# A change to a kernel

A Trainium2 kernel in raw Bass. Each change is traced through the code before it is run; then its result is given, and at the end why.

## The inputs

The reference program's inputs, by name, type and shape:

~~~text
x: float32 [8, 256, 144]
cond_1152: float32 [8, 144]
L0_cond_w_mod: float32 [144, 864]
L0_cond_b_mod: float32 [864]
L0_cond_w_qkv: float32 [144, 432]
L0_cond_b_qkv: float32 [432]
L0_cond_g_q: float32 [9]
L0_cond_g_k: float32 [9]
L0_cond_w_proj: float32 [144, 144]
L0_cond_b_proj: float32 [144]
L0_cond_w1: float32 [144, 576]
L0_cond_b1: float32 [576]
L0_cond_w2: float32 [576, 144]
L0_cond_b2: float32 [144]
~~~

## The kernel

This version passes the check below. Parts that the changes do not touch are left out, as marked.

~~~python
from contextlib import ExitStack
import concourse.bass as bass
from concourse import mybir
F32 = mybir.dt.float32
F16 = mybir.dt.float16
I32 = mybir.dt.int32
ACT = mybir.ActivationFunctionType
ALU = mybir.AluOpType
AX = mybir.AxisListType
ds = bass.ds
B, N, H = 8, 256, 144
NH, HD = 16, 9
MLP = 4 * H
P = 128
I = N // P
QKV = 3 * H
EPS = 1e-6
JG = 4
SLOT = 32
NC = 4
CW = H // NC
KR = 3 * CW + 2
HT = H // 2
FT = 120
NF = 5
FW = [FT, FT, FT, FT, MLP - 4 * FT]
U = 8
XS, WS = 2.0 ** 4, 2.0 ** 8
QS = 2.0 ** 12
UNSCALE = 1.0 / (XS * WS)
# ... lines 31 to 37 stand in the diff
    def after(self, b, name):
# ... lines 39 to 45 stand in the diff
        self.act = Steps(sem(tag + "_act"), "sq raw ln y0")
        self.pe = Steps(sem(tag + "_pe"), "kT qT")
        self.qkv = Steps(sem(tag + "_qkv"), "qkv")
        self.xpe = Steps(sem(tag + "_xpe"), "xT")
class Stats:
    def __init__(self, sem, tag, tiles):
        self.tiles = tiles
        self.of = slice(tiles.start, tiles.stop)
        self.bn = sem(tag + "_bn")
        self.act = Steps(sem(tag + "_ln"), "ln y0")
        self.root = Steps(sem(tag + "_root"), "n1 n2 rstd")
def build(nc, x, cT, w_mod, b_mod, w_qkv, g_q, g_k, w_proj, b_proj, w1, w2, b2, ident, lo_rows, out):
    with ExitStack() as ctx:
        def sb(name, shape, dt=F32):
            return ctx.enter_context(nc.sbuf_tensor(name, shape, dt))
        def sem(name):
            return ctx.enter_context(nc.semaphore(name))
        id32 = sb("id32", [P, P])
        id16 = sb("id16", [P, P], F16)
        lo_row = sb("lo_row", [KR, 1])
# ... lines 66 to 74 stand in the diff
        gqk = sb("gqk", [P, 2, HD])
        gp = sb("gp", [P, HD])
        gneg = sb("gneg", [P, HD])
        gabs = sb("gabs", [P, HD])
        gmax = sb("gmax", [P, 1])
        gsafe = sb("gsafe", [P, 1])
        ginv = sb("ginv", [P, 1])
        gbc = sb("gbc", [P, NH, HD])
        escale = sb("escale", [P, 1])
        flagf = sb("flagf", [P, 1])
        flag = sb("flag", [P, 1], I32)
        wq_m = sb("wq_m", [KR, NC, 2 * NH])
        wq_h = sb("wq_h", [KR, NC, QKV], F16)
        wq = sb("wq", [KR, NC, QKV], F16)
        w1s = sb("w1s", [KR, NC, MLP], F16)
        w2_sb = sb("w2_sb", [FT, NF, H])
        wp_sb = sb("wp_sb", [HT + 1, 2, H])
        xall = sb("xall", [P, B, I * H])
        bst = sb("bst", [P, B * I, 6])
        mv = sb("mv", [P, B * I, 2])
        ly = sb("ly", [P, B * I])
        y0 = sb("y0", [P, B * I])
        nt = sb("nt", [P, B * I])
        rstd = sb("rstd", [P, B * I])
        z = sb("z", [P, I, H])
        xa = sb("xa", [P, I, H])
        xm = sb("xm", [P, I, H])
# ... lines 102 to 104 left out
        ssum = sb("ssum", [P, I * 2 * NH])
        qly = sb("qly", [P, I * 2 * NH])
        qy0 = sb("qy0", [P, I * 2 * NH])
        qnt = sb("qnt", [P, I * 2 * NH])
        qrs = sb("qrs", [P, I * 2 * NH])
# ... lines 110 to 113 left out
        qst = sb("qst", [P, I * NH, SLOT], F16)
        kst = sb("kst", [P, I * NH, SLOT], F16)
        v = [sb(f"v{i}", [P, I, NH, SLOT]) for i in range(2)]
        kT = [sb(f"kT{i}", [P, JG, N], F16) for i in range(2)]
        qT = [sb(f"qT{i}", [P, JG, N], F16) for i in range(2)]
        shift = sb("shift", [P, B, I * NH * 3], F16)
        rmax = sb("rmax", [P, I * NH])
        sres = sb("sres", [P, I * NH])
# ... lines 122 to 128 stand in the diff
        o_ch = sb("o_ch", [HT + 1, 2, N])
        xt = sb("xt", [P, I, H])
        NB = B // 2
        T = 2 * I
# ... lines 133 to 141 left out
        wq_f = z2s[0:KR].rearrange("p a t c -> p (a t c)").rearrange("p (c n) -> p c n", c=NC)
        zst = sb("zst", [P, T * NC, P], F16)
        late = sb("late", [P, 2 * (NF * T * P + NC * T * P // 2 + T * H) + T * H])
        at = 0
        hT, zT, yo = [], [], []
        for i in range(2):
            hT.append(late[0:FT, at:at + NF * T * P].rearrange("p (f n) -> p f n", f=NF))
            at += NF * T * P
            zT.append(late[0:KR, at:at + NC * T * P // 2].bitcast(F16).rearrange("p (c n) -> p c n", c=NC))
            at += NC * T * P // 2
# ... lines 152 to 155 left out
        w1_f = late[0:KR, at // 2:at // 2 + NC * MLP].rearrange("p (c n) -> p c n", c=NC)
        w1_h = late[0:KR, at - NC * MLP // 2:at].bitcast(F16).rearrange("p (c n) -> p c n", c=NC)
        ps_s = ctx.enter_context(nc.psum_tensor("ps_s", [P, 4, 512], F32))
        ps_o = ctx.enter_context(nc.psum_tensor("ps_o", [P, 2, 512], F32))
        ps_x = ctx.enter_context(nc.psum_tensor("ps_x", [P, 2, 512], F32))
# ... lines 161 to 180 stand in the diff
        gen_dve = Steps(sem("gen_dve"), "s0 hi r1 mid r2 lo")
        prep = Prep(sem, "prep")
        v_in = sem("v_in")
        scored = sem("scored")
# ... lines 185 to 187 left out
        post_pe = Steps(sem("post_pe"), "otok och proj")
        post_dve = Steps(sem("post_dve"), "rden o och")
        res_dve = Steps(sem("res_dve"), "x1 bn0 bn1")
# ... lines 191 to 194 left out
        ln2_z = Steps(sem("ln2_z"), "z0 z1 z2 z3")
        ln2_mod = Steps(sem("ln2_mod"), "za zm")
        ln2_parts = Steps(sem("ln2_parts"), "zhi zlo")
        ln2_T = Steps(sem("ln2_T"), "zT0 zT1")
        stat2 = sem("stat2")
        root_dve = Steps(sem("root_dve"), "n1 n2 rstd")
        root_act = Steps(sem("root_act"), "ln y0")
        root_pool = sem("root_pool")
        ln2_pe = Steps(sem("ln2_pe"), "zT0 zT1")
# ... lines 204 to 206 left out
        fin_dve = Steps(sem("fin_dve"), "yg0 yo0 yg1 yo1")
        stored = [sem(f"stored{i}") for i in range(2)]
        block = ctx.enter_context(nc.Block())
        def xb(b):
            return xall[:, ds(b, 1), :].rearrange("p o (i c) -> p (o i) c", i=I)
        def proj_bank(n):
            return ps_o[:, 0, :] if n < B - 2 else ps_x[:, 1, :]
        def mb(b, k):
            return mbc[:, ds(b, 1), k * H:(k + 1) * H].broadcast_to([P, I, H])
        def is_later(b, S=prep):
            return S is prep and (not isinstance(b, int) or b > 0)
        def two_before(b):
            return not isinstance(b, int) or b > 1
        def needs_max(eng):
            eng.wait_ge(set_dve.sem, set_dve.after(0, "flag"))
            return eng.value_load(flag[0:1, 0:1], min_val=0, max_val=1)
# ... lines 223 to 241 stand in the diff
            for k in range(NB - 1):
                sp.wait_ge(fin_dve.sem, fin_dve.after(k, "yo1"))
                sp.dma_start(out[2 * k:2 * k + 2].rearrange("b (p i) c -> p b (i c)", i=I),
                             yo[k % 2]).then_inc(stored[k % 2], 16)
            for n in range(2):
                sp.wait_ge(fin_dve.sem, fin_dve.after(NB - 1, f"yo{n}"))
                sp.dma_start(out[B - 2 + n].rearrange("(p i) c -> p (i c)", i=I),
                             yo[(NB - 1) % 2][:, n, :]).then_inc(stored[(NB - 1) % 2], 16)
            sp.wait_ge(stored[0], 16 * (NB // 2))
            sp.wait_ge(stored[1], 16 * (NB // 2 + 1))
        @block.gpsimd
        def _(pool):
# ... lines 254 to 259 left out
            nc.gpsimd.memset(xst[:, :, 3 * CW:KR], XS).then_inc(ones_set, 1)
            nc.gpsimd.memset(zst[:, :, 3 * CW:KR], XS).then_inc(ones_set, 1)
            nc.gpsimd.memset(kst[:, :, 3 * HD:3 * HD + 3], QS).then_inc(ones_set, 1)
            for i in range(2):
# ... lines 264 to 292 stand in the diff
                nc.gpsimd.tensor_copy(qst[:, :, 3 * HD:3 * HD + 3],
                                      shift[:, ds(b, 1), :].rearrange("p o (t s) -> p (o t) s", s=3)
                                      ).then_inc(S.gain.sem, 1)
                pool.wait_ge(S.dve.sem, S.dve.after(b, "qn"))
                if is_later(b, S):
                    pool.wait_ge(S.dve.sem, S.dve.after(b - 1, "qlo"))
                nc.gpsimd.tensor_tensor(qg[:], qn[:], gbc[:].rearrange("p (o h) d -> p o (h d)", o=1)
                                        .broadcast_to([P, I, H]), ALU.mult).then_inc(S.gain.sem, 1)
            def v_slots(b, par):
                pool.wait_ge(prep.act.sem, prep.act.after(b, "raw"))
                if two_before(b):
# ... lines 304 to 313 stand in the diff
                    standardise(b, pre)
                    modulate(b, pre)
# ... lines 316 to 323 stand in the diff
            v_slots(0, 0)
            gains(0, prep)
            pool.wait_ge(rest_stats.root.sem, rest_stats.root.after(0, "rstd"))
            standardise(2, prep)
            modulate(2, prep)
            def iteration(n, par, norms=True):
                v_slots(n + 1, 1 - par)
                gains(n + 1, prep)
                if norms:
# ... lines 333 to 340 stand in the diff
                iteration(it * 2 + 1, 1)
            iteration(B - 4, 0)
            iteration(B - 3, 1, norms=False)
            iteration(B - 2, 0, norms=False)
            pool.wait_ge(ld_w1, 16)
            nc.gpsimd.tensor_scalar(w1_h, w1_f, WS, lo_row[:, 0:1], ALU.mult, ALU.mult).then_inc(w1_made, 1)
            def by_batch(t):
                return t.rearrange("p (b i) c -> p b i c", i=I)
# ... lines 349 to 354 stand in the diff
                nc.gpsimd.tensor_tensor(by_batch(z2a), by_batch(z2), m2(k, A2), ALU.mult).then_inc(ln2_mod.sem, 1)
                pool.wait_ge(ln2_mod.sem, ln2_mod.after(k, "za"))
                if k:
                    pool.wait_ge(ln2_parts.sem, ln2_parts.after(k - 1, "zlo"))
                nc.gpsimd.tensor_tensor(by_batch(z2m), by_batch(z2a), m2(k, B2), ALU.add).then_inc(ln2_mod.sem, 1)
# ... lines 360 to 363 left out
            nc.gpsimd.tensor_scalar(ly2[:, EARLY:], mv2[:, EARLY:, 1], EPS, None, ALU.add).then_inc(root_pool, 1)
# ... lines 365 to 367 left out
        @block.scalar
        def _(act):
            act.dma_start(gqk[:, 0, :], g_q.rearrange("(o c) -> o c", o=1).broadcast_to([P, HD])).then_inc(ld_g, 16)
            act.dma_start(gqk[:, 1, :], g_k.rearrange("(o c) -> o c", o=1).broadcast_to([P, HD])).then_inc(ld_g, 16)
# ... lines 372 to 378 stand in the diff
                nc.scalar.activation(ly[:, S.of], mv[:, S.of, 1], ACT.Ln, bias=eps[:, 0:1]).then_inc(S.act.sem, 1)
# ... lines 380 to 385 stand in the diff
                    act.wait_ge(S.dve.sem, S.dve.after(b - 1, "ssum"))
                nc.scalar.activation(sq[:], ps_x[:, :, 0:2 * H], ACT.Square, scale=UNSCALE / 3.0).then_inc(S.act.sem, 1)
            def raw_out(b, S):
                if is_later(b, S):
                    act.wait_ge(S.dve.sem, S.dve.after(b - 1, "qn"))
                    act.wait_ge(v_in, b)
                nc.scalar.activation(raw[:], ps_x[:, :, 0:QKV], ACT.Copy).then_inc(S.act.sem, 1)
            def roots(b, S):
                act.wait_ge(S.dve.sem, S.dve.after(b, "ssum"))
                nc.scalar.activation(qly[:], ssum[:], ACT.Ln, bias=eps[:, 0:1]).then_inc(S.act.sem, 1)
                act.wait_ge(S.act.sem, S.act.after(b, "ln"))
                if is_later(b, S):
                    act.wait_ge(S.dve.sem, S.dve.after(b - 1, "rstd"))
                nc.scalar.activation(qy0[:], qly[:], ACT.Exp, scale=-0.5).then_inc(S.act.sem, 1)
# ... lines 400 to 410 left out
            x_roots(rest_stats)
            def exponentials(n, u):
                act.wait_ge(scored, n * U + u + 1)
                if is_later(n) or u >= NP:
                    act.wait_ge(summed, n * U + (u - NP + 1))
                nc.scalar.activation(pT[u % NP].rearrange("p g n -> p (g n)"),
                                     ps_s[:, 2 * (u % 2):2 * (u % 2) + 2, :].rearrange("p a n -> p (a n)"),
                                     ACT.Exp, scale=escale[:, 0:1]).then_inc(exped, 1)
            def output(n, pair, par):
                act.wait_ge(summed, n * U + 4 * (pair + 1))
                nc.scalar.activation(oT[par][:, 2 * pair:2 * pair + 2, :].rearrange("p j n -> p (j n)"), ps_o[:, 1, :],
                                     ACT.Copy).then_inc(o_out, 1)
            def early_roots():
                act.wait_ge(stat2, EARLY)
                nc.scalar.activation(ly2[:, 0:EARLY], mv2[:, 0:EARLY, 1], ACT.Ln, bias=eps[:, 0:1]).then_inc(root_act.sem, 1)
                act.wait_ge(root_act.sem, root_act.after(0, "ln"))
# ... lines 427 to 432 stand in the diff
                if not first:
# ... lines 434 to 440 stand in the diff
                    early_roots()
                exponentials(n, 4)
                output(n, 0, par)
                exponentials(n, 5)
                exponentials(n, 6)
                exponentials(n, 7)
            iteration(0, 0, first=True)
# ... lines 448 to 455 left out
            for k in range(NB):
                for f in range(NF):
# ... lines 458 to 460 left out
                    nc.scalar.activation(hT[k % 2][0:FW[f], f, :], ps_s[0:FW[f], (NF * k + f) % 4, :],
                                         ACT.Gelu_apprx_tanh, scale=UNSCALE).then_inc(gelued, 1)
        @block.vector
        def _(dve):
            D = set_dve
# ... lines 466 to 479 stand in the diff
            nc.vector.tensor_scalar(gneg[:], gp[:], -1.0, None, ALU.mult).then_inc(D.sem, 1)
            done("gneg")
            nc.vector.tensor_tensor(gabs[:], gp[:], gneg[:], ALU.max).then_inc(D.sem, 1)
            done("gabs")
            nc.vector.tensor_reduce(gmax[:], gabs[:], AX.X, ALU.max).then_inc(D.sem, 1)
            done("gmax")
            nc.vector.tensor_scalar(gsafe[:], gmax[:], 1e-30, None, ALU.max).then_inc(D.sem, 1)
            done("gsafe")
            nc.vector.reciprocal(ginv[:], gsafe[:]).then_inc(D.sem, 1)
            done("ginv")
            nc.vector.tensor_scalar(gbc[:], gp[:].unsqueeze(1).broadcast_to([P, NH, HD]), ginv[:, 0:1], None,
                                    ALU.mult).then_inc(D.sem, 1)
            nc.vector.tensor_scalar(escale[:], gsafe[:], 1.0 / (3.0 * QS * QS), None, ALU.mult).then_inc(D.sem, 1)
# ... lines 493 to 536 stand in the diff
                slots = xst[:, :, 0:3 * CW].rearrange("p t (s w) -> p t s w", w=CW)
                if not is_later(b, S):
                    dve.wait_ge(ones_set, 6)
                nc.vector.tensor_copy(slots[:, :, 0:3:2, :], xc.unsqueeze(2).broadcast_to([P, I * NC, 2, CW])
                                      ).then_inc(S.x.sem, 1)
                dve.wait_ge(S.x.sem, S.x.after(b, "xhi"))
                nc.vector.tensor_tensor(slots[:, :, 1, :], xc, slots[:, :, 0, :], ALU.subtract).then_inc(S.x.sem, 1)
            def xT_out(b, S, bank=x_bank):
                dve.wait_ge(S.xpe.sem, S.xpe.after(b, "xT"))
                if is_later(b, S):
                    dve.wait_ge(S.qkv.sem, S.qkv.after(b - 1, "qkv"))
                nc.vector.tensor_copy(xT[:], bank[0:KR]).then_inc(S.x.sem, 1)
            def sums(b, S):
                dve.wait_ge(S.act.sem, S.act.after(b, "sq"))
                nc.vector.tensor_reduce(ssum[:], sq[:].rearrange("p i (h d) -> p (i h) d", d=HD), AX.X, ALU.add
                                        ).then_inc(S.dve.sem, 1)
            def norm_qk(b, S):
                dve.wait_ge(S.act.sem, S.act.after(b, "y0"))
                newton(nc, dve, S.dve, b, qnt[:], qy0[:], ssum[:], qrs[:])
                dve.wait_ge(S.dve.sem, S.dve.after(b, "rstd"))
# ... lines 557 to 564 left out
            def split_k(b, S):
# ... lines 566 to 573 left out
                nc.vector.tensor_tensor(slots[:, :, 2, :], kh, slots[:, :, 0, :], ALU.subtract).then_inc(S.dve.sem, 1)
            def split_q(b, S):
# ... lines 576 to 581 left out
                nc.vector.tensor_tensor(slots[:, :, 1, :], qh, slots[:, :, 0, :], ALU.subtract).then_inc(S.dve.sem, 1)
# ... lines 583 to 587 left out
            def q_out(b, S, par):
                dve.wait_ge(S.pe.sem, S.pe.after(b, "qT"))
                if S is prep and two_before(b):
                    dve.wait_ge(scored, (b - 1) * U)
                nc.vector.tensor_copy(qT[par][:], bank16(0)).then_inc(S.dve.sem, 1)
            def maxima(b):
                for m in range(I * NH // 2):
                    dve.wait_ge(gen_pe, b * (I * NH // 2) + m + 1)
                    h = m // 8 * NH + m % 8 // 4 * 8 + m % 4
                    nc.vector.tensor_reduce(rmax[:, h:h + 5:4], ps_x[:, m % 2, :].rearrange("p (h n) -> p h n", h=2),
                                            AX.X, ALU.max).then_inc(gen_max, 1)
                dve.wait_ge(gen_max, (b + 1) * (I * NH // 2))
                part = shift[:, ds(b, 1), :].rearrange("p o (t s) -> p (o t) s", s=3)
                nc.vector.tensor_scalar(sres[:], rmax[:], -1.0 / QS, None, ALU.mult).then_inc(gen_dve.sem, 1)
                for s, (name, made) in enumerate((("s0", "hi"), ("r1", "mid"), ("r2", "lo"))):
                    dve.wait_ge(gen_dve.sem, gen_dve.after(b, name))
                    nc.vector.tensor_copy(part[:, :, s], sres[:]).then_inc(gen_dve.sem, 1)
# ... lines 605 to 611 stand in the diff
                dve.wait_ge(gen_stats.root.sem, gen_stats.root.after(0, "rstd"))
                with dve.Fori(0, B) as b:
                    stack(b, pre)
                    xT_out(b, pre)
                    sums(b, pre)
                    norm_qk(b, pre)
                    split_k(b, pre)
                    split_q(b, pre)
                    k_out(b, pre, 0)
# ... lines 621 to 639 stand in the diff
                nc.vector.reciprocal(rden[:], ot[:, :, HD]).then_inc(post_dve.sem, 1)
                dve.wait_ge(post_dve.sem, post_dve.after(n, "rden"))
                nc.vector.tensor_tensor(o_tok[:], ot[:, :, 0:HD], rden[:].unsqueeze(2).broadcast_to([P, I * NH, HD]),
                                        ALU.mult).then_inc(post_dve.sem, 1)
            def channels(n):
                dve.wait_ge(post_pe.sem, post_pe.after(n, "och"))
                nc.vector.tensor_copy(o_ch[0:HT], ps_x[0:HT, 0, :].rearrange("p (c n) -> p c n", c=2)).then_inc(post_dve.sem, 1)
            def projected(n):
                dve.wait_ge(post_pe.sem, post_pe.after(n, "proj"))
                nc.vector.tensor_tensor(xt[:], proj_bank(n)[:, 0:I * H].rearrange("p (i c) -> p i c", i=I), mb(n, GA),
                                        ALU.mult).then_inc(gated, 1)
            def residual(n):
                dve.wait_ge(gated, n + 1)
                nc.vector.tensor_tensor(xb(n), xb(n), xt[:], ALU.add).then_inc(res_dve.sem, 1)
                dve.wait_ge(res_dve.sem, res_dve.after(n, "x1"))
                for i in range(I):
                    nc.vector.bn_stats(bst[:, n * I + i, :], xall[:, n, i * H:(i + 1) * H]).then_inc(res_dve.sem, 1)
# ... lines 657 to 688 left out
            def standardise2(k):
                if k:
                    dve.wait_ge(ln2_mod.sem, ln2_mod.after(k - 1, "za"))
                xk = xall[:, 2 * k:2 * k + 2, :].rearrange("p b (i c) -> p (b i) c", i=I)
                for t in range(T):
                    nc.vector.tensor_scalar(z2[:, t, :], xk[:, t, :], mv2[:, T * k + t, 0:1],
                                            rstd2[:, T * k + t:T * k + t + 1],
                                            ALU.subtract, ALU.mult).then_inc(ln2_z.sem, 1)
            def stack2(k):
# ... lines 698 to 705 left out
                nc.vector.tensor_tensor(slots[:, :, 1, :], zc, slots[:, :, 0, :], ALU.subtract).then_inc(ln2_parts.sem, 1)
            def zT_out(k):
                for h in range(2):
# ... lines 709 to 711 left out
                    nc.vector.tensor_copy(zT[k % 2][:, 2 * h:2 * h + 2, :], bank16(h, 2)[0:KR]).then_inc(ln2_T.sem, 1)
            def aggregate(tiles):
                dve.wait_ge(res_dve.sem, res_dve.after((tiles.stop - 1) // I, "bn1"))
                for t in tiles:
                    nc.vector.bn_aggr(mv2[:, t, :], bst[:, t, :]).then_inc(stat2, 1)
            def roots(part, tiles):
                dve.wait_ge(stat2, tiles.stop)
                r = slice(tiles.start, tiles.stop)
                newton(nc, dve, root_dve, part, nt2[:, r], y2[:, r], mv2[:, r, 1], rstd2[:, r])
                dve.wait_ge(root_dve.sem, root_dve.after(part, "rstd"))
            def final(k):
                for n in range(2):
# ... lines 724 to 727 left out
                    nc.vector.tensor_tensor(yg[:, n, :].rearrange("p (i c) -> p i c", i=I),
                                            ps_o[:, n, 0:I * H].rearrange("p (i c) -> p i c", i=I), mb(b, GM),
                                            ALU.mult).then_inc(fin_dve.sem, 1)
# ... lines 731 to 740 left out
            dve.wait_ge(root_act.sem, root_act.after(0, "y0"))
# ... lines 742 to 745 left out
            nc.vector.scalar_tensor_tensor(w1s[:], w1_f, WS, w1_h, ALU.mult, ALU.subtract).then_inc(w1_made, 1)
# ... lines 747 to 767 left out
            stack2(3)
            final(1)
            zT_out(3)
            final(2)
# ... lines 772 to 784 stand in the diff
                for c in range(NC):
                    for i in range(I):
                        tr = nc.tensor.transpose(bank[0:KR, c, i * P:(i + 1) * P], xst[:, i * NC + c, 0:KR], id16[:])
                tr.then_inc(S.xpe.sem, 1)
            def make_qkv(b, S):
                pe.wait_ge(S.x.sem, S.x.after(b, "xT"))
                for i in range(I):
                    for c in range(NC):
                        mm = nc.tensor.matmul(ps_x[:, i, 0:QKV], xT[:, c, i * P:(i + 1) * P], wq[:, c, :],
                                              start=(c == 0), stop=(c == NC - 1))
                mm.then_inc(S.qkv.sem, 1)
            def transpose_heads(b, S, st, bank):
                for j in range(JG):
                    for i in range(I):
                        tr = nc.tensor.transpose(bank16(bank)[:, j, i * P:(i + 1) * P],
                                                 st[:, i * NH + 4 * j:i * NH + 4 * j + 4, :].rearrange("p h s -> p (h s)"),
                                                 id16[:])
# ... lines 802 to 813 left out
            with pe.If(needs_max(pe) == 1):
                with pe.Fori(0, B) as b:
# ... lines 816 to 822 left out
                    for m in range(I * NH // 2):
                        if m >= 2:
                            pe.wait_ge(gen_max, b * (I * NH // 2) + (m - 1))
                        i = m // (NH // 2)
                        for g in range(2):
                            j, rows = 2 * (m % 8 // 4) + g, row_group(m % 4)
                            mm = nc.tensor.matmul(ps_x[:, m % 2, g * N:(g + 1) * N], qT[0][rows, j, i * P:(i + 1) * P],
                                                  kT[0][rows, j, :], start=True, stop=True)
                        mm.then_inc(gen_pe, 1)
# ... lines 832 to 838 left out
            def scores(n, u, par):
                hp, i = divmod(u, 2)
                if u == 0:
                    pe.wait_ge(prep.dve.sem, prep.dve.after(n, "qT"))
                if is_later(n) or u >= 2:
                    pe.wait_ge(exped, n * U + (u - 1))
                for half in range(2):
                    for a in range(2):
                        j, rows = 2 * (hp // 2) + half, row_group(2 * (hp % 2) + a)
                        mm = nc.tensor.matmul(ps_s[:, 2 * (u % 2) + a, half * N:(half + 1) * N],
                                              kT[par][rows, j, i * P:(i + 1) * P], qT[par][rows, j, :],
                                              start=True, stop=True)
                mm.then_inc(scored, 1)
            def values(n, u, par):
# ... lines 853 to 858 left out
                for g in range(4):
                    h = 8 * (j // 2) + 4 * (g % 2) + 2 * (j % 2) + g // 2
                    mm = nc.tensor.matmul(ps_o[SLOT * g:SLOT * (g + 1), 1, (j % 2) * N:(j % 2 + 1) * N], v[par][:, i, h, :],
                                          pT[u % NP][:, g, :], start=(i == 0), stop=(i == I - 1))
                mm.then_inc(summed, 1)
# ... lines 864 to 878 left out
            def project(n):
                pe.wait_ge(post_dve.sem, post_dve.after(n, "och"))
                for i in range(I):
                    for c in range(2):
                        k = HT + 1 - c
                        mm = nc.tensor.matmul(proj_bank(n)[:, i * H:(i + 1) * H], o_ch[0:k, c, i * P:(i + 1) * P], wp_sb[0:k, c, :],
                                              start=(c == 0), stop=(c == 1))
                mm.then_inc(post_pe.sem, 1)
            def iteration(n, par, first=False, makes=True, ahead=True):
# ... lines 888 to 913 left out
                scores(n, 6, par)
                if makes:
                    if not first:
# ... lines 917 to 919 left out
                scores(n, 7, par)
                if makes:
                    scores(n + 1, 0, 1 - par)
                values(n, 6, par)
                if ahead:
                    pe.wait_ge(prep.dve.sem, prep.dve.after(n + 1, "qT"))
                    make_qkv(n + 2, prep)
# ... lines 927 to 934 stand in the diff
                iteration(it * 2 + 2, 0)
            iteration(B - 3, 1)
            iteration(B - 2, 0, ahead=False)
            def transpose_z(k):
                pe.wait_ge(ln2_parts.sem, ln2_parts.after(k, "zlo"))
                for h in range(2):
                    if k:
                        pe.wait_ge(ln2_T.sem, ln2_T.after(k - 1, f"zT{h}"))
                    for c in range(2):
                        for t in range(T):
                            tr = nc.tensor.transpose(bank16(h, 2)[0:KR, c, t * P:(t + 1) * P],
                                                     zst[:, t * NC + 2 * h + c, 0:KR], id16[:])
                    tr.then_inc(ln2_pe.sem, 1)
            def hidden(k, tiles):
                pe.wait_ge(ln2_T.sem, ln2_T.after(k, "zT1"))
                for f in tiles:
# ... lines 951 to 953 left out
                    for c in range(NC):
                        mm = nc.tensor.matmul(ps_s[0:FW[f], m % 4, :], w1s[:, c, f * FT:f * FT + FW[f]], zT[k % 2][:, c, :],
                                              start=(c == 0), stop=(c == NC - 1))
                    mm.then_inc(hid_pe, 1)
            def mlp_out(k, batches=range(2)):
# ... lines 959 to 962 left out
                for n in batches:
                    if k:
                        pe.wait_ge(fin_dve.sem, fin_dve.after(k - 1, f"yg{n}"))
                    for i in range(I):
                        t = n * I + i
                        for f in range(NF):
                            r = FW[f] + (f == NF - 1)
                            mm = nc.tensor.matmul(ps_o[:, n, i * H:(i + 1) * H], hT[k % 2][0:r, f, t * P:(t + 1) * P],
                                                  w2_sb[0:r, f, :], start=(f == 0), stop=(f == NF - 1))
                    mm.then_inc(y_pe, 1)
# ... lines 973 to 1013 left out
def newton(nc, dve, steps, b, t, y, var, result):
    nc.vector.scalar_tensor_tensor(t, y, HALF_STEP, y, ALU.mult, ALU.mult).then_inc(steps.sem, 1)
    dve.wait_ge(steps.sem, steps.after(b, "n1"))
    nc.vector.scalar_tensor_tensor(t, var, EPS, t, ALU.add, ALU.mult).then_inc(steps.sem, 1)
    dve.wait_ge(steps.sem, steps.after(b, "n2"))
    nc.vector.scalar_tensor_tensor(result, t, 1.5, y, ALU.add, ALU.mult).then_inc(steps.sem, 1)
# ... lines 1020 to 1063 left out
~~~

## The check

Each version is built for the chip and then run in the instruction-level simulator with its race detector on. The run must end, and the outputs must be finite and agree with the reference within bounds. A version can fail by a data race, a semaphore race, a deadlock, NaN or inf, wrong values, a read of memory that it has not written, or a refusal by the build. The simulator fills memory that was never written with NaN and refuses most reads of bytes that still belong to an earlier tile.

## Change 1, to the kernel above

~~~diff
--- before.py
+++ after.py
@@ -31,7 +31,7 @@
 SAFE_BOUND = 60.0
 HALF_STEP = -0.5
 MODS = 6
-A1, A2, B1, B2, GA, GM = range(MODS)
+B1, A1, B2, A2, GA, GM = range(MODS)
 class Steps:
     def __init__(self, sem, names):
         self.sem, self.names = sem, names.split()
@@ -39,7 +39,7 @@
         return b * len(self.names) + (self.names.index(name) + 1)
 class Prep:
     def __init__(self, sem, tag):
-        self.pool = Steps(sem(tag + "_pool"), "z0 z1 za xm")
+        self.mx = Steps(sem(tag + "_mx"), "z0 z1 za xm")
         self.gain = Steps(sem(tag + "_gain"), "sh qg")
         self.dve = Steps(sem(tag + "_dve"), "ssum n1 n2 rstd kn qn khi klo qhi qlo kT qT")
         self.x = Steps(sem(tag + "_x"), "xhi xlo xT")
@@ -66,9 +66,8 @@
         eps = sb("eps", [P, 1])
         c_sb = sb("c_sb", [HT, 2, B])
         c_e = sb("c_e", [HT, 2, B])
-        c_s = sb("c_s", [HT, 2, B])
-        bm_sb = sb("bm_sb", [B, 6 * H])
-        mod = sb("mod", [B, 6 * H])
+        c_s = sb("c_s", [HT + 1, 2, B])
+        xs_one = sb("xs_one", [P, 1])
         mrow = sb("mrow", [B, MODS, H])
         mod_rows = nc.dram_tensor("mod_rows", [B, MODS * H], F32).ap()
         mbc = sb("mbc", [P, B, MODS * H])
@@ -122,7 +121,7 @@
         NP = 4
         pTs = sb("pTs", [P, NP, 4 * N])
         pT = [pTs[:, i, :].rearrange("p (g n) -> p g n", g=4) for i in range(NP)]
-        wm_sb = pTs[0:HT].rearrange("p i n -> p (i n)")[:, 0:12 * H].rearrange("p (h n) -> p h n", h=2)
+        wm_sb = pTs[0:HT + 1].rearrange("p i n -> p (i n)")[:, 0:12 * H].rearrange("p (h n) -> p h n", h=2)
         oT = [sb(f"oT{i}", [P, JG, N]) for i in range(2)]
         rden = sb("rden", [P, I * NH])
         o_tok = sb("o_tok", [P, I * NH, HD])
@@ -161,20 +160,21 @@
         def bank16(i, c=4):
             return ps_x[:, i, :].bitcast(F16).rearrange("p (c n) -> p c n", c=c)
         x_bank = ps_o[:, 0, :].bitcast(F16).rearrange("p (c n) -> p c n", c=NC)
-        ld_c, ld_wm, ld_x, ld_wq, ld_id, ld_g, ld_w, ld_w1, ld_b = (
-            sem(s) for s in "ld_c ld_wm ld_x ld_wq ld_id ld_g ld_w ld_w1 ld_b".split())
+        ld_c, ld_wm, ld_x, ld_rest, ld_wq, ld_id, ld_g, ld_w, ld_w1 = (
+            sem(s) for s in "ld_c ld_wm ld_x ld_rest ld_wq ld_id ld_g ld_w ld_w1".split())
         rows_out = sem("rows_out")
         zeroed = sem("zeroed")
         ones_set = sem("ones_set")
         mod_bc = [sem(f"mod_bc{b}") for b in range(B)]
         w1_made = sem("w1_made")
-        set_dve = Steps(sem("set_dve"), "eps c1 c2 c_s gp gneg gabs gmax gsafe ginv gbc escale flagf flag "
-                        "id16 mod mA mB mG mean centred wq_h wq")
+        set_dve = Steps(sem("set_dve"), "eps xs_one c_one c1 c2 c_s mean centred gp gneg gabs gmax gsafe ginv gbc "
+                        "escale flagf flag id16 wq")
         first_stats = Stats(sem, "first_stats", range(2 * I))
         rest_stats = Stats(sem, "rest_stats", range(2 * I, B * I))
         gen_stats = Stats(sem, "gen_stats", range(2 * I, B * I))
-        set_act = Steps(sem("set_act"), "c_e")
-        set_pe = sem("set_pe")
+        set_act = Steps(sem("set_act"), "c_e B01 A01 mA mB mG")
+        wq_hi = sem("wq_hi")
+        set_pe = Steps(sem("set_pe"), "first rows")
         pre = Prep(sem, "pre")
         gen_pe = sem("gen_pe")
         gen_max = sem("gen_max")
@@ -223,19 +223,23 @@
         @block.sync
         def _(sp):
             sp.dma_start(c_sb[:], cT).then_inc(ld_c, 16)
-            sp.dma_start(wm_sb, w_mod).then_inc(ld_wm, 16)
-            sp.dma_start(id32[:], ident).then_inc(ld_id, 16)
-            sp.dma_start(xall[:], x.rearrange("b (p i) c -> p b (i c)", i=I)).then_inc(ld_x, 16)
+            xp = x.rearrange("b (p i) c -> p b (i c)", i=I)
+            sp.dma_start(xall[:, 0:2], xp[:, 0:2]).then_inc(ld_x, 16)
             sp.dma_start(wq_f, w_qkv).then_inc(ld_wq, 16)
             sp.dma_start(lo_row[:], lo_rows).then_inc(ld_wq, 16)
+            sp.dma_start(wm_sb[0:HT], w_mod).then_inc(ld_wm, 16)
+            sp.dma_start(wm_sb[HT:HT + 1, 0, :], b_mod.rearrange("(o c) -> o c", o=1)).then_inc(ld_wm, 16)
+            sp.dma_start(id32[:], ident).then_inc(ld_id, 16)
+            sp.dma_start(xall[:, 2:B], xp[:, 2:B]).then_inc(ld_rest, 16)
             sp.dma_start(w2_sb[:], w2).then_inc(ld_w, 16)
             sp.dma_start(wp_sb[0:HT], w_proj).then_inc(ld_w, 16)
             sp.dma_start(wp_sb[HT:HT + 1, 0, :], b_proj.rearrange("(o c) -> o c", o=1)).then_inc(ld_w, 16)
-            sp.wait_ge(set_dve.sem, set_dve.after(0, "mG"))
+            sp.wait_ge(set_act.sem, set_act.after(0, "mG"))
             sp.dma_start(mod_rows, mrow[:].rearrange("b m h -> b (m h)")).then_inc(rows_out, 16)
             sp.wait_ge(rows_out, 16)
-            for b in range(B):
-                sp.dma_start(mbc[:, b, :], mod_rows[b:b + 1, :].broadcast_to([P, MODS * H])).then_inc(mod_bc[b], 16)
+            for b in (2, 3, 0, 1, 4, 5, 6, 7):
+                k = B2 * H if b < 2 else 0
+                sp.dma_start(mbc[:, b, k:], mod_rows[b:b + 1, k:].broadcast_to([P, MODS * H - k])).then_inc(mod_bc[b], 16)
             sp.dma_start(w1_f, w1).then_inc(ld_w1, 16)
             sp.wait_ge(ld_w, 48)
             sp.dma_start(w2_sb[FW[-1]:FW[-1] + 1, NF - 1, :], b2.rearrange("(o c) -> o c", o=1)).then_inc(b2_row, 16)
@@ -264,29 +268,32 @@
                 nc.gpsimd.memset(v[i][:, :, :, HD:HD + 1], 1.0 / UNSCALE).then_inc(ones_set, 1)
             def standardise(b, S):
                 if is_later(b, S):
-                    pool.wait_ge(S.pool.sem, S.pool.after(b - 1, "za"))
+                    pool.wait_ge(S.mx.sem, S.mx.after(b - 1, "za"))
                 if S is prep:
                     for i in range(I):
                         t = b * I + i
                         nc.gpsimd.tensor_scalar(z[:, i, :], xall[:, b, i * H:(i + 1) * H], mv[:, t, 0:1], rstd[:, t:t + 1],
-                                                ALU.subtract, ALU.mult).then_inc(S.pool.sem, 1)
+                                                ALU.subtract, ALU.mult).then_inc(S.mx.sem, 1)
                     return
                 nc.gpsimd.tensor_tensor(z[:], xb(b), mv[:, ds(b * I, I), 0:1].broadcast_to([P, I, H]),
-                                        ALU.subtract).then_inc(S.pool.sem, 1)
-                pool.wait_ge(S.pool.sem, S.pool.after(b, "z0"))
+                                        ALU.subtract).then_inc(S.mx.sem, 1)
+                pool.wait_ge(S.mx.sem, S.mx.after(b, "z0"))
                 nc.gpsimd.tensor_tensor(z[:], z[:], rstd[:, ds(b * I, I)].unsqueeze(2).broadcast_to([P, I, H]),
-                                        ALU.mult).then_inc(S.pool.sem, 1)
+                                        ALU.mult).then_inc(S.mx.sem, 1)
             def modulate(b, S):
-                if isinstance(b, int):
-                    pool.wait_ge(mod_bc[b], 16)
+                if S is prep:
+                    if b < 2:
+                        pool.wait_ge(set_act.sem, set_act.after(0, "A01"))
+                    else:
+                        pool.wait_ge(mod_bc[b], 16)
                 if is_later(b, S):
-                    pool.wait_ge(S.pool.sem, S.pool.after(b - 1, "xm"))
-                pool.wait_ge(S.pool.sem, S.pool.after(b, "z1"))
-                nc.gpsimd.tensor_tensor(xa[:], z[:], mb(b, A1), ALU.mult).then_inc(S.pool.sem, 1)
-                pool.wait_ge(S.pool.sem, S.pool.after(b, "za"))
+                    pool.wait_ge(S.mx.sem, S.mx.after(b - 1, "xm"))
+                pool.wait_ge(S.mx.sem, S.mx.after(b, "z1"))
+                nc.gpsimd.tensor_tensor(xa[:], z[:], mb(b, A1), ALU.mult).then_inc(S.mx.sem, 1)
+                pool.wait_ge(S.mx.sem, S.mx.after(b, "za"))
                 if is_later(b, S):
                     pool.wait_ge(S.x.sem, S.x.after(b - 1, "xlo"))
-                nc.gpsimd.tensor_tensor(xm[:], xa[:], mb(b, B1), ALU.add).then_inc(S.pool.sem, 1)
+                nc.gpsimd.tensor_tensor(xm[:], xa[:], mb(b, B1), ALU.add).then_inc(S.mx.sem, 1)
             def gains(b, S):
                 if is_later(b, S):
                     pool.wait_ge(S.pe.sem, S.pe.after(b - 1, "qT"))
@@ -304,10 +311,13 @@
                     pool.wait_ge(summed, (b - 1) * U)
                 nc.gpsimd.tensor_copy(v[par][:, :, :, 0:HD],
                                       raw[:, :, 2 * H:3 * H].rearrange("p i (h d) -> p i h d", d=HD)).then_inc(v_in, 1)
+            pool.wait_ge(set_dve.sem, set_dve.after(0, "centred"))
+            nc.gpsimd.tensor_scalar(wq_h[:], wq_f, WS, lo_row[:, 0:1], ALU.mult, ALU.mult).then_inc(wq_hi, 1)
             with pool.If(needs_max(pool) == 1):
                 pool.wait_ge(first_stats.root.sem, first_stats.root.after(0, "rstd"))
                 pool.wait_ge(gen_stats.root.sem, gen_stats.root.after(0, "rstd"))
-                for b in range(B):
+                pool.wait_ge(set_act.sem, set_act.after(0, "A01"))
+                for b in range(2, B):
                     pool.wait_ge(mod_bc[b], 16)
                 with pool.Fori(0, B) as b:
                     pool.wait_ge(gen_dve.sem, gen_dve.after(b - 1, "lo"))
@@ -316,8 +326,6 @@
                     gains(b, pre)
                 pool.wait_ge(gen_dve.sem, gen_dve.after(B - 1, "lo"))
             pool.wait_ge(first_stats.root.sem, first_stats.root.after(0, "rstd"))
-            standardise(0, prep)
-            modulate(0, prep)
             standardise(1, prep)
             modulate(1, prep)
             pool.wait_ge(ones_set, 6)
@@ -333,8 +341,6 @@
                     standardise(n + 3, prep)
                     modulate(n + 3, prep)
             iteration(0, 0)
-            for b in range(4, B):
-                pool.wait_ge(mod_bc[b], 16)
             iteration(1, 1)
             for it in range(1, 2):
                 iteration(it * 2, 0)
@@ -349,6 +355,9 @@
             def m2(k, r):
                 return mbc[:, 2 * k:2 * k + 2, r * H:(r + 1) * H].unsqueeze(2).broadcast_to([P, 2, I, H])
             def modulate2(k):
+                if k == 0:
+                    for b in range(2):
+                        pool.wait_ge(mod_bc[b], 16)
                 pool.wait_ge(ln2_z.sem, ln2_z.after(k, "z3"))
                 if k:
                     pool.wait_ge(ln2_mod.sem, ln2_mod.after(k - 1, "zm"))
@@ -372,7 +381,6 @@
             act.preload_act_table_set("natural_log_exp_and_others")
             act.wait_ge(ld_c, 16)
             nc.scalar.activation(c_e[:], c_sb[:], ACT.Exp, scale=-1.0).then_inc(set_act.sem, 1)
-            act.dma_start(bm_sb[:], b_mod.rearrange("(o c) -> o c", o=1).broadcast_to([B, 6 * H])).then_inc(ld_b, 16)
             act.wait_ge(set_dve.sem, set_dve.after(0, "eps"))
             def x_roots(S):
                 act.wait_ge(S.bn, 2 * len(S.tiles))
@@ -380,6 +388,17 @@
                 act.wait_ge(S.act.sem, S.act.after(0, "ln"))
                 nc.scalar.activation(y0[:, S.of], ly[:, S.of], ACT.Exp, scale=-0.5).then_inc(S.act.sem, 1)
             x_roots(first_stats)
+            act.wait_ge(set_dve.sem, set_dve.after(0, "xs_one"))
+            act.wait_ge(set_pe.sem, set_pe.after(0, "first"))
+            nc.scalar.activation(mbc[:, 0:2, B1 * H:(B1 + 1) * H], ps_s[:, 2:4, 0:H], ACT.Copy, scale=XS).then_inc(set_act.sem, 1)
+            nc.scalar.activation(mbc[:, 0:2, A1 * H:(A1 + 1) * H], ps_s[:, 2:4, H:2 * H], ACT.Identity, scale=XS,
+                                 bias=xs_one[:, 0:1]).then_inc(set_act.sem, 1)
+            act.wait_ge(set_pe.sem, set_pe.after(0, "rows"))
+            m3 = ps_s[0:B, 0:2, 0:3 * H].rearrange("b a (k h) -> b a k h", k=3)
+            nc.scalar.activation(mrow[:, A1:A2 + 1:2, :], m3[:, :, 1, :], ACT.Identity, scale=XS,
+                                 bias=xs_one[0:B, 0:1]).then_inc(set_act.sem, 1)
+            nc.scalar.activation(mrow[:, B1:B2 + 1:2, :], m3[:, :, 0, :], ACT.Copy, scale=XS).then_inc(set_act.sem, 1)
+            nc.scalar.activation(mrow[:, GA:GM + 1, :], m3[:, :, 2, :], ACT.Copy).then_inc(set_act.sem, 1)
             def squares(b, S):
                 act.wait_ge(S.qkv.sem, S.qkv.after(b, "qkv"))
                 if is_later(b, S):
@@ -427,6 +446,8 @@
                 nc.scalar.activation(y2[:, 0:EARLY], ly2[:, 0:EARLY], ACT.Exp, scale=-0.5).then_inc(root_act.sem, 1)
             def iteration(n, par, first=False, makes=True, ahead=True):
                 exponentials(n, 0)
+                if first:
+                    exponentials(n, 1)
                 if makes:
                     squares(n + 1, prep)
                     raw_out(n + 1, prep)
@@ -434,7 +455,8 @@
                     output(n - 1, 1, 1 - par)
                 if makes:
                     roots(n + 1, prep)
-                exponentials(n, 1)
+                if not first:
+                    exponentials(n, 1)
                 exponentials(n, 2)
                 exponentials(n, 3)
                 if not makes:
@@ -466,14 +488,48 @@
             def done(name):
                 dve.wait_ge(D.sem, D.after(0, name))
             nc.vector.memset(eps[:], EPS).then_inc(D.sem, 1)
+            nc.vector.memset(xs_one[:], XS).then_inc(D.sem, 1)
+            nc.vector.memset(c_s[64:HT + 1], 1.0).then_inc(D.sem, 1)
             nc.vector.memset(o_ch[64:HT + 1], 1.0).then_inc(o_ones, 1)
             nc.vector.memset(hT[0][FW[-1]:FW[-1] + 1, NF - 1, :], 1.0).then_inc(h_ones, 1)
             dve.wait_ge(set_act.sem, set_act.after(0, "c_e"))
             nc.vector.tensor_scalar(c_e[:], c_e[:], 1.0, None, ALU.add).then_inc(D.sem, 1)
             done("c1")
-            nc.vector.reciprocal(c_s[:], c_e[:]).then_inc(D.sem, 1)
+            nc.vector.reciprocal(c_s[0:HT], c_e[:]).then_inc(D.sem, 1)
             done("c2")
-            nc.vector.tensor_tensor(c_s[:], c_s[:], c_sb[:], ALU.mult).then_inc(D.sem, 1)
+            nc.vector.tensor_tensor(c_s[0:HT], c_s[0:HT], c_sb[:], ALU.mult).then_inc(D.sem, 1)
+            xi = xall[:].rearrange("p b (i c) -> p (b i) c", i=I)
+            def x_stats(S):
+                for t in S.tiles:
+                    nc.vector.bn_stats(bst[:, t, :], xi[:, t, :]).then_inc(S.bn, 1)
+            def x_aggregate(S):
+                dve.wait_ge(S.bn, len(S.tiles))
+                for t in S.tiles:
+                    nc.vector.bn_aggr(mv[:, t, :], bst[:, t, :]).then_inc(S.bn, 1)
+            def x_newton(S):
+                dve.wait_ge(S.act.sem, S.act.after(0, "y0"))
+                newton(nc, dve, S.root, 0, nt[:, S.of], y0[:, S.of], mv[:, S.of, 1], rstd[:, S.of])
+            dve.wait_ge(ld_x, 16)
+            x_stats(first_stats)
+            x_aggregate(first_stats)
+            x_newton(first_stats)
+            def standardise_first():
+                dve.wait_ge(first_stats.root.sem, first_stats.root.after(0, "rstd"))
+                for i in range(I):
+                    nc.vector.tensor_scalar(z[:, i, :], xi[:, i, :], mv[:, i, 0:1], rstd[:, i:i + 1],
+                                            ALU.subtract, ALU.mult).then_inc(prep.mx.sem, 1)
+            def modulate_first():
+                dve.wait_ge(set_act.sem, set_act.after(0, "A01"))
+                dve.wait_ge(prep.mx.sem, prep.mx.after(0, "z1"))
+                nc.vector.tensor_tensor(xa[:], z[:], mb(0, A1), ALU.mult).then_inc(prep.mx.sem, 1)
+                dve.wait_ge(prep.mx.sem, prep.mx.after(0, "za"))
+                nc.vector.tensor_tensor(xm[:], xa[:], mb(0, B1), ALU.add).then_inc(prep.mx.sem, 1)
+            dve.wait_ge(ld_wq, 32)
+            wh = wq_f[:, :, 0:2 * H].rearrange("p c (h d) -> p c h d", d=HD)
+            nc.vector.tensor_reduce(wq_m[:], wh, AX.X, ALU.add).then_inc(D.sem, 1)
+            done("mean")
+            nc.vector.scalar_tensor_tensor(wh, wq_m[:].unsqueeze(3).broadcast_to([KR, NC, 2 * NH, HD]), -1.0 / HD, wh,
+                                           ALU.mult, ALU.add).then_inc(D.sem, 1)
             dve.wait_ge(ld_g, 32)
             nc.vector.tensor_tensor(gp[:], gqk[:, 0, :], gqk[:, 1, :], ALU.mult).then_inc(D.sem, 1)
             done("gp")
@@ -493,44 +549,13 @@
             nc.vector.tensor_scalar(flagf[:], gmax[:], SAFE_BOUND / 3.0, None, ALU.is_gt).then_inc(D.sem, 1)
             done("flagf")
             nc.vector.tensor_copy(flag[:], flagf[:]).then_inc(D.sem, 1)
-            xi = xall[:].rearrange("p b (i c) -> p (b i) c", i=I)
-            def x_stats(S):
-                for t in S.tiles:
-                    nc.vector.bn_stats(bst[:, t, :], xi[:, t, :]).then_inc(S.bn, 1)
-            def x_aggregate(S):
-                dve.wait_ge(S.bn, len(S.tiles))
-                for t in S.tiles:
-                    nc.vector.bn_aggr(mv[:, t, :], bst[:, t, :]).then_inc(S.bn, 1)
-            def x_newton(S):
-                dve.wait_ge(S.act.sem, S.act.after(0, "y0"))
-                newton(nc, dve, S.root, 0, nt[:, S.of], y0[:, S.of], mv[:, S.of, 1], rstd[:, S.of])
-            dve.wait_ge(ld_x, 16)
-            x_stats(first_stats)
             dve.wait_ge(ld_id, 16)
             nc.vector.tensor_copy(id16[:], id32[:]).then_inc(D.sem, 1)
-            dve.wait_ge(set_pe, 1)
-            dve.wait_ge(ld_b, 16)
-            nc.vector.tensor_tensor(mod[:].rearrange("b (a n) -> b a n", a=2), ps_s[0:B, 0:2, 0:3 * H],
-                                    bm_sb[:].rearrange("b (a n) -> b a n", a=2), ALU.add).then_inc(D.sem, 1)
-            done("mod")
-            m3 = mod[:].rearrange("b (a k h) -> b a k h", a=2, k=3)
-            nc.vector.tensor_scalar(mrow[:, A1:A1 + 2, :], m3[:, :, 1, :], 1.0, XS, ALU.add, ALU.mult).then_inc(D.sem, 1)
-            nc.vector.tensor_scalar(mrow[:, B1:B1 + 2, :], m3[:, :, 0, :], XS, None, ALU.mult).then_inc(D.sem, 1)
-            nc.vector.tensor_copy(mrow[:, GA:GA + 2, :], m3[:, :, 2, :]).then_inc(D.sem, 1)
-            x_aggregate(first_stats)
-            dve.wait_ge(ld_wq, 32)
-            wh = wq_f[:, :, 0:2 * H].rearrange("p c (h d) -> p c h d", d=HD)
-            nc.vector.tensor_reduce(wq_m[:], wh, AX.X, ALU.add).then_inc(D.sem, 1)
-            x_newton(first_stats)
-            done("mean")
-            nc.vector.scalar_tensor_tensor(wh, wq_m[:].unsqueeze(3).broadcast_to([KR, NC, 2 * NH, HD]), -1.0 / HD, wh,
-                                           ALU.mult, ALU.add).then_inc(D.sem, 1)
-            done("centred")
-            nc.vector.tensor_scalar(wq_h[:], wq_f, WS, lo_row[:, 0:1], ALU.mult, ALU.mult).then_inc(D.sem, 1)
-            done("wq_h")
-            nc.vector.scalar_tensor_tensor(wq[:], wq_f, WS, wq_h[:], ALU.mult, ALU.subtract).then_inc(D.sem, 1)
+            def split_weights():
+                dve.wait_ge(wq_hi, 1)
+                nc.vector.scalar_tensor_tensor(wq[:], wq_f, WS, wq_h[:], ALU.mult, ALU.subtract).then_inc(D.sem, 1)
             def stack(b, S):
-                dve.wait_ge(S.pool.sem, S.pool.after(b, "xm"))
+                dve.wait_ge(S.mx.sem, S.mx.after(b, "xm"))
                 if is_later(b, S):
                     dve.wait_ge(S.xpe.sem, S.xpe.after(b - 1, "xT"))
                 xc = xm[:].rearrange("p i (c w) -> p (i c) w", w=CW)
@@ -605,7 +630,9 @@
                     if s < 2:
                         dve.wait_ge(gen_dve.sem, gen_dve.after(b, made))
                         nc.vector.tensor_tensor(sres[:], sres[:], part[:, :, s], ALU.subtract).then_inc(gen_dve.sem, 1)
+            split_weights()
             with dve.If(needs_max(dve) == 1):
+                dve.wait_ge(ld_rest, 16)
                 x_stats(gen_stats)
                 x_aggregate(gen_stats)
                 x_newton(gen_stats)
@@ -621,19 +648,22 @@
                     q_out(b, pre, 0)
                     maxima(b)
                 dve.wait_ge(gen_dve.sem, gen_dve.after(B - 1, "lo"))
+            standardise_first()
+            modulate_first()
             stack(0, prep)
             xT_out(0, prep)
+            dve.wait_ge(ld_rest, 16)
             x_stats(rest_stats)
+            sums(0, prep)
             stack(1, prep)
-            sums(0, prep)
-            xT_out(1, prep)
-            x_aggregate(rest_stats)
             norm_qk(0, prep)
             split_k(0, prep)
             split_q(0, prep)
-            x_newton(rest_stats)
+            xT_out(1, prep)
             k_out(0, prep, 0)
             q_out(0, prep, 0)
+            x_aggregate(rest_stats)
+            x_newton(rest_stats)
             def normalise(n):
                 dve.wait_ge(post_pe.sem, post_pe.after(n, "otok"))
                 ot = ps_x[:].rearrange("p i (h s) -> p (i h) s", s=SLOT)
@@ -772,13 +802,20 @@
             final(3)
         @block.tensor
         def _(pe):
-            pe.wait_ge(ld_wm, 16)
+            pe.wait_ge(ld_wm, 32)
             pe.wait_ge(set_dve.sem, set_dve.after(0, "c_s"))
+            for b in range(2):
+                for h in range(2):
+                    k = HT + 1 - h
+                    mm = nc.tensor.matmul(ps_s[:, 2 + b, 0:2 * H], c_s[0:k, h, b:b + 1].broadcast_to([k, P]), wm_sb[0:k, h, 0:2 * H],
+                                          start=(h == 0), stop=(h == 1))
+            mm.then_inc(set_pe.sem, 1)
             for a in range(2):
                 for h in range(2):
-                    mm = nc.tensor.matmul(ps_s[0:B, a, 0:3 * H], c_s[:, h, :], wm_sb[:, h, a * 3 * H:(a + 1) * 3 * H],
+                    k = HT + 1 - h
+                    mm = nc.tensor.matmul(ps_s[0:B, a, 0:3 * H], c_s[0:k, h, :], wm_sb[0:k, h, a * 3 * H:(a + 1) * 3 * H],
                                           start=(h == 0), stop=(h == 1))
-            mm.then_inc(set_pe, 1)
+            mm.then_inc(set_pe.sem, 1)
             pe.wait_ge(set_dve.sem, set_dve.after(0, "wq"))
             def transpose_x(b, S, bank=x_bank):
                 pe.wait_ge(S.x.sem, S.x.after(b, "xlo"))
@@ -927,8 +964,8 @@
             pe.wait_ge(ld_w, 48)
             pe.wait_ge(o_ones, 1)
             pe.wait_ge(prep.dve.sem, prep.dve.after(0, "qT"))
+            scores(0, 0, 0)
             make_qkv(1, prep)
-            scores(0, 0, 0)
             iteration(0, 0, first=True)
             for it in range((B - 4) // 2):
                 iteration(it * 2 + 1, 1)
~~~

### Trace

1. Hunks in order.
 - The row order becomes B1=0, A1=1, B2=2, A2=3, GA=4, GM=5.
 - `Prep.pool` becomes `Prep.mx`, with the names z0 z1 za xm.
 - `c_s` grows to 73 rows, `xs_one` is new, `bm_sb` and `mod` go.
 - `wm_sb` takes a 73rd row.
 - Semaphores: `ld_b` goes; `ld_rest` and `wq_hi` come. `set_dve`, `set_act` and `set_pe` get new name lists.
 - SP: split x loads, a bias row for `wm_sb`, mbc loads in the order 2,3,0,1,4..7, and only columns from `B2*H` for b<2.
 - Pool: renamed waits, `wq_h` made here, batch 0 removed, the mod_bc waits for 4..7 removed, a mod_bc wait for 0 and 1 added in `modulate2`.
 - ACT: five modulation copies; `exponentials(n, 1)` moved for the first iteration.
 - DVE: set-up reordered, batch 0 standardised and modulated here, `split_weights`, prologue reordered.
 - PE: a broadcast matmul into ps_s banks 2,3; rows into banks 0,1; `scores(0,0,0)` before `make_qkv(1)`.

2. Row order. `m3[:, :, k, :]` has k=0 shift, 1 scale, 2 gate for halves a=0,1. `mrow[:, A1:A2 + 1:2, :]` is rows 1,3, `B1:B2 + 1:2` is rows 0,2, and `GA:GM + 1` is rows 4,5. Each has two rows. For b<2 the DMA writes columns 2H..6H and ACT writes 0..2H, so they are disjoint and together complete.

3. Bias row. `memset(c_s[64:HT + 1], 1.0)` sets rows 64..72, then the reciprocal overwrites 0..71. Does the memset finish first? `done("c1")` waits set_dve >= 4, which needs eps, xs_one, c_one and c1. Row 72 stays 1.0. The matmul uses k=73 for h=0 and k=72 for h=1, so row 72 of half 1, which is unwritten, is never read. PE waits ld_wm >= 32, both loads in full.

4. set_dve emission order: eps, xs_one, c_one, c1, c2, c_s, mean, centred, gp..flag, id16, wq. This matches the 20 names. set_act emits c_e, B01, A01, mA, mB, mG in its listed order. set_pe emits first, rows.

5. PSUM in the set-up. ACT reads banks 2,3 after `first`, while PE writes banks 0,1. ACT reads 0,1 after `rows`. Score units 0 and 1 reuse 0,1 and 2,3 after prep.dve qT of batch 0. That chain passes A01 (waited in `modulate_first`) and norm_qk's wait on an ACT y0 issued after mG; the Trainium skill gives ScalarE's queue as strict FIFO. The operands are SBUF into PE and PSUM into ACT with fp32 data, which the engines allow. One matmul fits a bank: 2H=288 and 3H=432 are under 512.

6. `wq_h` on Pool waits `centred`, which follows DVE's wait on ld_wq >= 32. DVE then waits wq_hi >= 1 for `wq`, and PE waits `wq`. No cycle appears: Pool's wait depends only on DVE's set-up, whose ACT needs (c_e, y0) precede any use of wq.

7. The moved batch 0 now shares prep.mx between DVE and Pool. After change 1, DVE issues
 `nc.vector.tensor_scalar(z[:, i, :], ...).then_inc(prep.mx.sem, 1)` twice (1, 2), then za (3), then xm (4). Pool issues for batch 1 `pool.wait_ge(S.mx.sem, S.mx.after(b - 1, "za"))`, threshold 0*4+3 = 3, and then its own z0 and z1 on the same semaphore.
 Can Pool's increments arrive before DVE's xm? At value 3, DVE passes `prep.mx.after(0, "za")` and starts xm. At the same value 3 Pool passes its wait and starts z0 of batch 1. Nothing orders these two. Pool's other earlier waits (rstd of first_stats, wq_h, the flag) do not involve xm.
 Value 4 can therefore come from DVE's xm or from Pool's z0; value 5 can even come from Pool's z0 and z1 with only three DVE increments.

8. Who waits on 4? `stack(0, prep)` begins `dve.wait_ge(S.mx.sem, S.mx.after(b, "xm"))`, threshold 4, and then reads xm into xst. Is xm ordered before that read by another line? It is issued on the same engine just before, but the Trainium skill warns that VectorE's DRAIN does not make a same-engine read-after-write safe without a semaphore. The wait meant to close it can be met by Pool's z0. Pool's modulate(1) also waits `after(0, "xm")` = 4, which its own z0 can meet; its later wait on z1 of batch 1, threshold 6, needs all of 4+2 increments and so does cover xm. `stack(0)` has no such later wait. Before the change all four increments came from Pool in queue order, and batch 1's z0 followed batch 0's xm. So this suspicion stands, on every schedule as a missing order, though the arithmetic might come out right in a given timing.

9. Batch 2 and on: Pool alone increments mx after batch 1's wait at 6, which requires DVE's four, so the later thresholds are single-sourced. The fault is confined to value 4 (and 5, which no shown line waits on).

10. mbc columns of GA for batches 0 and 1. `projected(n)` reads `mb(n, GA)` on DVE after waiting only on post_pe proj. Formerly Pool's modulate(0) waited mod_bc[0] and the order reached DVE through xm. Now Pool waits mod_bc[0] and mod_bc[1] only in `modulate2(0)`, before `ln2_z` z3, which is later than residual(0). Waits on mod_bc[2] and mod_bc[3] do not help: their loads are issued before those of batches 0 and 1. The DVE main iteration lies partly in lines left out; on the printed lines this is a second fault, a data race, met later than step 8.

11. x reads: `ld_rest` is waited by DVE before x_stats(rest_stats), and Pool's standardise(2) waits the rest root, which follows. Batches 0,1 follow ld_x. Moving `scores(0,0,0)` ahead leaves its wait on qT. ACT's `exponentials(0, 1)` ahead of squares(1) needs scored 2; the PE lines that issue score unit 1 are left out, and no cycle is shown.

12. Weighing. No build refusal, deadlock or unwritten read follows from the printed lines. The first fault met is the set-up wait on prep.mx >= 4, which DVE's xm and Pool's z0 of batch 1 can both satisfy, being unordered increments on one semaphore. The mbc GA read comes after it. The forecast is a semaphore race reported at that wait.

Verdict before the run: it fails with a semaphore race (chance of passing: 7 in 100).

### Result

The version failed with a semaphore race.

~~~text
SemaphoreRace: Pool (I-209) waits for semaphore $145 prep_mx >= 4, which can be met by DVE (I-1088) (incremented it to 4) and also by Pool (I-205) (incremented it to 5), Pool (I-206) (incremented it to 6): on hardware the wait may pass after either.
~~~

## Trying a fix

Steps 7 and 8 found this: I-209 is the wait for 4 in modulate(1), I-1088 is DVE's xm, and I-205 and I-206 are Pool's z0 and z1 of batch 1. Pool must await 4 before incrementing. The mod_bc order that step 10 did not find on the printed lines is made explicit too, in projected.

~~~diff
--- before.py
+++ after.py
@@ -327,4 +327,5 @@
                 pool.wait_ge(gen_dve.sem, gen_dve.after(B - 1, "lo"))
             pool.wait_ge(first_stats.root.sem, first_stats.root.after(0, "rstd"))
+            pool.wait_ge(prep.mx.sem, prep.mx.after(0, "xm"))
             standardise(1, prep)
             modulate(1, prep)
@@ -677,4 +678,6 @@
             def projected(n):
                 dve.wait_ge(post_pe.sem, post_pe.after(n, "proj"))
+                if n < 2:
+                    dve.wait_ge(mod_bc[n], 16)
                 nc.vector.tensor_tensor(xt[:], proj_bank(n)[:, 0:I * H].rearrange("p (i c) -> p i c", i=I), mb(n, GA),
                                         ALU.mult).then_inc(gated, 1)
~~~

Pool now adds to prep_mx only after DVE's four increments, so every wait for 2, 3 or 4 has one source. DVE's xm needs nothing from Pool after that wait, so no cycle arises. The wait in projected orders the GA columns of batches 0 and 1 after their loads, and assumes that n is a Python integer, as proj_bank suggests. Left-out prologue lines remain a risk. Chance of passing: 84 in 100.

The patched version passed the check.

The run confirms that the `"xm"` wait cures the race in the simulator; the patched version was not run on a chip. It gives up overlapping DVE's `xm` with Pool's batch 1 z0 and z1. "Pool must await 4" is too strong: a semaphore of batch 0's own would also do. The `projected` wait was not tested alone, rests on left-out lines and may be more order than needed.

## Why change 1 failed

A `wait_ge` for a count is safe from an increment that it did not count if that increment is ordered after the wait, or after the increments that it counted; here batch 1's z0 was ordered after neither. The race detector's message applies this rule. Before the change Pool made all the increments of that semaphore, then `prep.pool`, in its own program order, so batch 1's z0 always followed batch 0's `xm`.

A chip could be harmed (not run): `modulate(1)` is covered by its next wait, for z1, but `stack(0)` has no later wait of that kind.

The trace in hindsight. Step 7 decided it: Pool passes at 3, so the fourth increment has two possible makers. Step 8 names both waits for 4; the message prints the one on Pool, which on the printed lines is `modulate(1)`'s, while the trace leaned on `stack(0)`.

Step 10 concluded "on the printed lines this is a second fault, a data race". No run reported that race, and the patched version carries a wait for it, so its pass does not show that the order was missing. Lines left out may already supply that order. Step 11 rested on left-out lines as well, for score unit 1.

Step 3's "row 72 of half 1, which is unwritten" holds only for `wm_sb`; the memset of `c_s[64:HT + 1]` fills both halves of `c_s`. Apart from that sentence of step 3, the pass also supports steps 2 to 6 in the simulator.

To carry over. When part of a counted sequence moves to another engine, check each `wait_ge` on the shared semaphore: it is enough that every increment that it does not count is ordered after the wait, or after the increments that it counts. A wait for the step whose buffer is reused need not give that order; a semaphore for each engine's part avoids the question.
